# Pacing of the GpSimd indirect scatters that send routed token rows to the expert-sorted DRAM table

A Trainium2 kernel in raw Bass, reviewed for correctness before it was run.

## The reference

~~~python
import numpy as np
import jax
import jax.numpy as jnp
def _softmax(x, axis=-1):
    return jax.nn.softmax(x, axis=axis)
def _gelu(x):
    return jax.nn.gelu(x, approximate=True)
def _silu(x):
    return jax.nn.silu(x)
def _sigmoid(x):
    return jax.nn.sigmoid(x)
def _layernorm(x, axis=-1, eps=1e-05):
    m = jnp.mean(x, axis=axis, keepdims=True)
    v = jnp.var(x, axis=axis, keepdims=True)
    return (x - m) / jnp.sqrt(v + eps)
def _scatter_add(tgt, idx, src, axis=0):
    return tgt.at[idx].add(src)
def _segment_sum(src, seg, n):
    return jax.ops.segment_sum(src, seg, n)
kernel_name = 'mk_prb_d1_jaxref_r8_3d8673'
def setup_inputs(seed: int=0):
    np.random.seed(seed)
    _w = jnp.asarray
    def _L0_attn_setup():
        import jax, jax.numpy as jnp
        import numpy as np
        from jax import lax
        SPLIT = 8
        DIM = 16
        EPS = 1e-05
        def _branch(q, k, v, cw, cb, H_sp, W_sp, Hg, Wg):
            B, N, C = q.shape
            hd = C
            scale = hd ** (-0.5)
            wsz = H_sp * W_sp
            nh, nw = (Hg // H_sp, Wg // W_sp)
            def part(t):
                t = t.reshape(B, nh, H_sp, nw, W_sp, C).transpose(0, 1, 3, 2, 4, 5)
                return t.reshape(-1, wsz, 1, hd).transpose(0, 2, 1, 3)
            vimg = v.reshape(B, nh, H_sp, nw, W_sp, C).transpose(0, 1, 3, 5, 2, 4)
            vimg = vimg.reshape(-1, C, H_sp, W_sp)
            lepe = lax.conv_general_dilated(vimg, cw, (1, 1), [(1, 1), (1, 1)], dimension_numbers=('NCHW', 'OIHW', 'NCHW'), feature_group_count=C)
            lepe = lepe + cb[None, :, None, None]
            lepe = lepe.reshape(-1, 1, hd, wsz).transpose(0, 1, 3, 2)
            vw = vimg.reshape(-1, 1, hd, wsz).transpose(0, 1, 3, 2)
            attn = jax.nn.softmax(part(q) * scale @ jnp.swapaxes(part(k), -1, -2), axis=-1)
            out = attn @ vw + lepe
            out = out.transpose(0, 2, 1, 3).reshape(B, nh, nw, H_sp, W_sp, C)
            out = out.transpose(0, 1, 3, 2, 4, 5).reshape(B, N, C)
            return out
        key = jax.random.key(seed)
        ks = jax.random.split(key, 8)
        B, H, W = (8, 256, 256)
        d = DIM
        h = d // 2
        return {'x': jax.random.normal(ks[0], (B, H, W), jnp.float32), 'qkv_w': jax.random.normal(ks[1], (d, 3 * d), jnp.float32) * d ** (-0.5), 'conv_w0': jax.random.normal(ks[2], (h, 1, 3, 3), jnp.float32) * 0.3, 'conv_b0': jax.random.normal(ks[3], (h,), jnp.float32) * 0.02, 'conv_w1': jax.random.normal(ks[4], (h, 1, 3, 3), jnp.float32) * 0.3, 'conv_b1': jax.random.normal(ks[5], (h,), jnp.float32) * 0.02, 'proj_w': jax.random.normal(ks[6], (d, d), jnp.float32) * d ** (-0.5), 'proj_b': jax.random.normal(ks[7], (d,), jnp.float32) * 0.02, 'ln_w': jnp.ones((d,), jnp.float32), 'ln_b': jnp.zeros((d,), jnp.float32)}
    _L0_attn_in = _L0_attn_setup()
    def _L0_ffn_setup():
        import jax, jax.numpy as jnp
        import numpy as np
        H = 256
        I = 176
        E = 16
        G = 4
        TOPK_GROUP = 2
        TOP_K = 6
        N_SHARED = 2
        SCALE_FACTOR = 2.5
        B, S = (2, 256)
        def _gate(hs_flat, gate_weight, bias):
            T = hs_flat.shape[0]
            logits = hs_flat @ gate_weight.T
            scores = jax.nn.sigmoid(logits)
            scores_for_choice = scores + bias[None, :]
            gs = scores_for_choice.reshape(T, G, E // G)
            group_scores = jnp.sum(jax.lax.top_k(gs, 2)[0], axis=-1)
            _, group_idx = jax.lax.top_k(group_scores, TOPK_GROUP)
            group_mask = jnp.zeros((T, G), scores.dtype).at[jnp.arange(T)[:, None], group_idx].set(1.0)
            score_mask = jnp.repeat(group_mask, E // G, axis=1)
            tmp_scores = jnp.where(score_mask > 0, scores_for_choice, 0.0)
            _, topk_idx = jax.lax.top_k(tmp_scores, TOP_K)
            topk_weight = jnp.take_along_axis(scores, topk_idx, axis=1)
            topk_weight = topk_weight / (jnp.sum(topk_weight, axis=-1, keepdims=True) + 1e-20)
            topk_weight = topk_weight * SCALE_FACTOR
            return (topk_idx, topk_weight)
        key = jax.random.key(seed)
        ks = jax.random.split(key, 8)
        scale = 0.01
        SI = I * N_SHARED
        return {'hidden_states': jax.random.normal(ks[0], (B, S, H), jnp.float32), 'gate_weight': jax.random.uniform(ks[1], (E, H), jnp.float32, -0.05, 0.05), 'e_score_correction_bias': jnp.zeros((E,), jnp.float32), 'gate_proj': jax.random.normal(ks[2], (E, I, H), jnp.float32) * scale, 'up_proj': jax.random.normal(ks[3], (E, I, H), jnp.float32) * scale, 'down_proj': jax.random.normal(ks[4], (E, H, I), jnp.float32) * scale, 'shared_gate_w': jax.random.normal(ks[5], (SI, H), jnp.float32) * scale, 'shared_up_w': jax.random.normal(ks[6], (SI, H), jnp.float32) * scale, 'shared_down_w': jax.random.normal(ks[7], (H, SI), jnp.float32) * scale}
    _L0_ffn_in = _L0_ffn_setup()
    _d = {'L0_attn_x': _L0_attn_in['x'], 'L0_attn_qkv_w': _L0_attn_in['qkv_w'], 'L0_attn_conv_w0': _L0_attn_in['conv_w0'], 'L0_attn_conv_b0': _L0_attn_in['conv_b0'], 'L0_attn_conv_w1': _L0_attn_in['conv_w1'], 'L0_attn_conv_b1': _L0_attn_in['conv_b1'], 'L0_attn_proj_w': _L0_attn_in['proj_w'], 'L0_attn_proj_b': _L0_attn_in['proj_b'], 'L0_attn_ln_w': _L0_attn_in['ln_w'], 'L0_attn_ln_b': _L0_attn_in['ln_b'], 'L0_ffn_gate_weight': _L0_ffn_in['gate_weight'], 'L0_ffn_e_score_correction_bias': _L0_ffn_in['e_score_correction_bias'], 'L0_ffn_gate_proj': _L0_ffn_in['gate_proj'], 'L0_ffn_up_proj': _L0_ffn_in['up_proj'], 'L0_ffn_down_proj': _L0_ffn_in['down_proj'], 'L0_ffn_shared_gate_w': _L0_ffn_in['shared_gate_w'], 'L0_ffn_shared_up_w': _L0_ffn_in['shared_up_w'], 'L0_ffn_shared_down_w': _L0_ffn_in['shared_down_w']}
    _x0 = _d['L0_attn_x']
    _d['L0_attn_x'] = jax.random.normal(jax.random.fold_in(jax.random.key(seed), 1), (2, 1024, 256), dtype=_x0.dtype)
    del _x0
    return _d
def reference(L0_attn_x, L0_attn_qkv_w, L0_attn_conv_w0, L0_attn_conv_b0, L0_attn_conv_w1, L0_attn_conv_b1, L0_attn_proj_w, L0_attn_proj_b, L0_attn_ln_w, L0_attn_ln_b, L0_ffn_gate_weight, L0_ffn_e_score_correction_bias, L0_ffn_gate_proj, L0_ffn_up_proj, L0_ffn_down_proj, L0_ffn_shared_gate_w, L0_ffn_shared_up_w, L0_ffn_shared_down_w):
    def _L0_attn_ref(x, qkv_w, conv_w0, conv_b0, conv_w1, conv_b1, proj_w, proj_b, ln_w, ln_b):
        import jax, jax.numpy as jnp
        import numpy as np
        from jax import lax
        SPLIT = 8
        DIM = 16
        EPS = 1e-05
        def _branch(q, k, v, cw, cb, H_sp, W_sp, Hg, Wg):
            B, N, C = q.shape
            hd = C
            scale = hd ** (-0.5)
            wsz = H_sp * W_sp
            nh, nw = (Hg // H_sp, Wg // W_sp)
            def part(t):
                t = t.reshape(B, nh, H_sp, nw, W_sp, C).transpose(0, 1, 3, 2, 4, 5)
                return t.reshape(-1, wsz, 1, hd).transpose(0, 2, 1, 3)
            vimg = v.reshape(B, nh, H_sp, nw, W_sp, C).transpose(0, 1, 3, 5, 2, 4)
            vimg = vimg.reshape(-1, C, H_sp, W_sp)
            lepe = lax.conv_general_dilated(vimg, cw, (1, 1), [(1, 1), (1, 1)], dimension_numbers=('NCHW', 'OIHW', 'NCHW'), feature_group_count=C)
            lepe = lepe + cb[None, :, None, None]
            lepe = lepe.reshape(-1, 1, hd, wsz).transpose(0, 1, 3, 2)
            vw = vimg.reshape(-1, 1, hd, wsz).transpose(0, 1, 3, 2)
            attn = jax.nn.softmax(part(q) * scale @ jnp.swapaxes(part(k), -1, -2), axis=-1)
            out = attn @ vw + lepe
            out = out.transpose(0, 2, 1, 3).reshape(B, nh, nw, H_sp, W_sp, C)
            out = out.transpose(0, 1, 3, 2, 4, 5).reshape(B, N, C)
            return out
        B, H, W = x.shape
        Hg, Wg = (H // 4, W // 4)
        C = DIM
        tok = x.reshape(B, H * W // C, C)
        qkv = (tok @ qkv_w).reshape(B, -1, 3, C)
        q, k, v = (qkv[:, :, 0], qkv[:, :, 1], qkv[:, :, 2])
        h = C // 2
        x1 = _branch(q[..., :h], k[..., :h], v[..., :h], conv_w0, conv_b0, 1, SPLIT, Hg, Wg)
        x2 = _branch(q[..., h:], k[..., h:], v[..., h:], conv_w1, conv_b1, SPLIT, 1, Hg, Wg)
        att = jnp.concatenate([x1, x2], axis=-1) @ proj_w + proj_b
        mu = att.mean(-1, keepdims=True)
        var = ((att - mu) ** 2).mean(-1, keepdims=True)
        normed = (att - mu) * lax.rsqrt(var + EPS) * ln_w + ln_b
        tok = tok + normed
        return jnp.transpose(tok, (0, 2, 1)).reshape(B, H, W)
    def _L0_ffn_ref(hidden_states, gate_weight, e_score_correction_bias, gate_proj, up_proj, down_proj, shared_gate_w, shared_up_w, shared_down_w):
        import jax, jax.numpy as jnp
        import numpy as np
        H = 256
        I = 176
        E = 16
        G = 4
        TOPK_GROUP = 2
        TOP_K = 6
        N_SHARED = 2
        SCALE_FACTOR = 2.5
        B, S = (2, 256)
        def _gate(hs_flat, gate_weight, bias):
            T = hs_flat.shape[0]
            logits = hs_flat @ gate_weight.T
            scores = jax.nn.sigmoid(logits)
            scores_for_choice = scores + bias[None, :]
            gs = scores_for_choice.reshape(T, G, E // G)
            group_scores = jnp.sum(jax.lax.top_k(gs, 2)[0], axis=-1)
            _, group_idx = jax.lax.top_k(group_scores, TOPK_GROUP)
            group_mask = jnp.zeros((T, G), scores.dtype).at[jnp.arange(T)[:, None], group_idx].set(1.0)
            score_mask = jnp.repeat(group_mask, E // G, axis=1)
            tmp_scores = jnp.where(score_mask > 0, scores_for_choice, 0.0)
            _, topk_idx = jax.lax.top_k(tmp_scores, TOP_K)
            topk_weight = jnp.take_along_axis(scores, topk_idx, axis=1)
            topk_weight = topk_weight / (jnp.sum(topk_weight, axis=-1, keepdims=True) + 1e-20)
            topk_weight = topk_weight * SCALE_FACTOR
            return (topk_idx, topk_weight)
        b, s, h = hidden_states.shape
        hs = hidden_states.reshape(-1, h)
        T = hs.shape[0]
        topk_idx, topk_weight = _gate(hs, gate_weight, e_score_correction_bias)
        comb = jnp.zeros((T, E), hs.dtype).at[jnp.arange(T)[:, None], topk_idx].add(topk_weight)
        out = jnp.zeros_like(hs)
        for e in range(E):
            g = hs @ gate_proj[e].T
            u = hs @ up_proj[e].T
            inter = jax.nn.silu(g) * u
            out = out + comb[:, e:e + 1] * (inter @ down_proj[e].T)
        y = out.reshape(b, s, h)
        sg = hidden_states @ shared_gate_w.T
        su = hidden_states @ shared_up_w.T
        shared_out = jax.nn.silu(sg) * su @ shared_down_w.T
        return y + shared_out
    x = L0_attn_x
    xn = _layernorm(x, axis=-1)
    x = x + _L0_attn_ref(xn, L0_attn_qkv_w, L0_attn_conv_w0, L0_attn_conv_b0, L0_attn_conv_w1, L0_attn_conv_b1, L0_attn_proj_w, L0_attn_proj_b, L0_attn_ln_w, L0_attn_ln_b) + _L0_ffn_ref(xn, L0_ffn_gate_weight, L0_ffn_e_score_correction_bias, L0_ffn_gate_proj, L0_ffn_up_proj, L0_ffn_down_proj, L0_ffn_shared_gate_w, L0_ffn_shared_up_w, L0_ffn_shared_down_w)
    return x
_drawn_inputs = setup_inputs
def setup_inputs(seed=0):
    import zlib
    import numpy as np
    out = dict(_drawn_inputs(seed))
    spreads = {'L0_attn_ln_w': (1.0, 0.2),
     'L0_attn_ln_b': (0.0, 0.1),
     'L0_ffn_e_score_correction_bias': (0.0, 0.8)}
    factors = {'L0_attn_conv_b1': 3.861,
     'L0_attn_proj_b': 2.912,
     'L0_ffn_gate_weight': 8.0,
     'L0_ffn_gate_proj': 8.0,
     'L0_ffn_up_proj': 8.0,
     'L0_ffn_down_proj': 8.0,
     'L0_ffn_shared_gate_w': 8.0,
     'L0_ffn_shared_up_w': 8.0,
     'L0_ffn_shared_down_w': 8.0,
     'L0_attn_conv_b0': 3.847}
    for name, (base, spread) in spreads.items():
        noise = np.random.default_rng([zlib.crc32(name.encode()), seed]).standard_normal(out[name].shape)
        drawn = base * np.exp(spread * noise) if base else spread * noise
        out[name] = jnp.asarray(drawn.astype(out[name].dtype))
    for name, factor in factors.items():
        out[name] = (out[name] * factor).astype(out[name].dtype)
    return out
~~~

## The kernel before

This version passed the check below.

Parts that the change does not touch are left out, as marked.

~~~python
from contextlib import ExitStack
import concourse.bass as bass
from concourse import mybir
F32 = mybir.dt.float32
F32R = mybir.dt.float32r
I32 = mybir.dt.int32
ALU = mybir.AluOpType
ACT = mybir.ActivationFunctionType
AX = mybir.AxisListType
P = 128
B = 2
ROWS = 1024
H = 256
KT = H // P
T = B * ROWS
C = 16
TOK = H // C
WIN = 8
HD = C // 2
NE = 16
TOP = 6
I = 176
HALF = I // 2
SI = 2 * I
NBLK = 4
BT = T // NBLK
TILES = BT // P
SHARED = -(-SI // P)
UNITS = SHARED * NBLK
UP = 2 * KT * P
WTILE = UP + H
LN_EPS = 1e-5
COMBO = 3 * HD * P
NT = T * TOP // P + NE - 1
RT = NT + 1
KEEP = 8
REC = KT * 2 * I + 2 * H
XW = H + NE
RING = 7
BURST = 3
YRING = 4
WINDOW_OPS = (41, 41, 41, 41)
AHEAD = 18
MARKS = (5, 9, 12, 15, 16)
PARTS = 6
READY = {0: 0, MARKS[0] * TOP - NE + 1: 1, MARKS[1] * TOP - NE + 1: 2}
SENT = ((0, MARKS[0]), (MARKS[0], MARKS[1]), (MARKS[1], TOK))
DONE = {0: MARKS[1] * TOP + NE - 1, MARKS[1]: MARKS[2] * TOP + NE - 1, MARKS[2]: MARKS[3] * TOP + NE - 1, MARKS[3]: NT}
C_QKV, C_PROJ, C_GATE = 0, 3 * C, 4 * C
C_ROW = C_GATE + KT * NE
R_BIAS, R_LNW, R_LNB, R_PB, R_CW, R_CB = 0, NE, NE + C, NE + 2 * C, NE + 3 * C, NE + 3 * C + 6 * HD
CONSTS = C_ROW + R_CB + 1
WARM_UP = 16
VISITS = C // 2
PREFIX_AT, ROWS_AT = 1, 6
EARLY_UNITS = {3: 0, 5: 1}
QKV_JOBS = B * WIN * 2
EARLY_JOBS = QKV_JOBS // 2
FIRST_JOBS = 3
LO_POOL = 4
ROUTE_PLAN = {-1: 4, 0: 1, 1: 13, 2: 9, 3: 10, 4: 12, 5: 10, 6: 9, 7: 9}
HEADS_PLAN = {9: 2, 10: 2, 11: 2}
TAIL = NE - 2
XCHUNKS = ((0, 4), (4, 10), (10, 16))
OUT_CHUNKS = ((0, 4), (4, 8), (8, 12), (12, 15), (15, 16))
ATTX_AT = {37: ((0, 0),), 38: ((0, 1),), 39: ((0, 2),), 40: ((0, 3),), 41: ((1, 0),), 42: ((1, 1),), 43: ((1, 2),), 44: ((1, 3),),
           63: ((2, 0),), 64: ((2, 1),), 65: ((2, 2),), 66: ((2, 3),), 83: ((3, 0), (3, 1)), 84: ((3, 2), (3, 3))}
TRANSPOSES_AT = {47: (0,), 48: (1,), 49: (2,), 50: (3,), 51: (4,), 52: (5,), 53: (6,), 54: (7,),
                 86: (8, 9), 87: (10, 11), 88: (12, 13), 89: (14, 15)}
XN_AT = 87
PROJECTIONS_AT = {91 + j: (j,) for j in range(8)}
WEIGHTS_AT = 20
NORM_AT = 100
WIDE = 3
FETCHES = tuple((c, k) for c in range(0, TOK - 1, WIDE) for k in range(TOP))
BACK_RING = 3
LAST = TOK - 1
ADD_AT = {}
for _n in range(24):
    ADD_AT.setdefault(75 + 3 * _n // 2, []).append(_n)
def quota_until(t):
    return min(sum(WINDOW_OPS) - AHEAD, (36 * t + 19) // 20)
def attention_quota(t):
    return quota_until(t + 1) - quota_until(t)
def late_jobs(s):
    n = FIRST_JOBS + 2 * s
    return [i for i in (n, n + 1) if FIRST_JOBS <= i < EARLY_JOBS]
def on_vector(n):
    return n >= EARLY_JOBS and n % 4 == 3
def job(n):
    if n < EARLY_JOBS:
        return 0, n // 2, n % 2
    return 1, n % WIN, (n - EARLY_JOBS) // WIN
class Tally:
    def __init__(self):
        self.n = 0
    def add(self, k=1):
        self.n += k
    def value(self):
        return self.n
def build(nc, x, wall, wexp, consts, out):
    ctx = ExitStack()
    with ctx:
        cursor = [16512]
        def at(name, shape, dt=F32, offset=None):
            size = 4
            for n in shape[1:]:
                size *= n
            if offset is None:
                offset = cursor[0]
                cursor[0] += -(-size // 32) * 32
            return nc.alloc_sbuf_tensor_at(name, shape, dt, offset=offset)
        def sem(name):
            return ctx.enter_context(nc.semaphore(name))
        xn_dram = nc.dram_tensor("xn_dram", [T, H], F32).ap()
        xs_dram = nc.dram_tensor("xs_dram", [NT * P, XW], F32).ap()
        y_dram = nc.dram_tensor("y_dram", [NT * P, H], F32).ap()
        yacc = at("yacc", [P, TOK * H])
        prod = at("prod", [P, 2, HD * P])
        sc = at("sc", [P, HD * P])
        cst = at("cst", [P, CONSTS])
        ident = at("ident", [P, P])
        mask8 = at("mask8", [P, WIN])
        stats = at("stats", [P, TOK, 6])
        mv = at("mv", [P, TOK, 2])
        rstd = at("rstd", [P, TOK])
        expo = at("expo", [P, 8])
        idle = at("idle", [P, 1])
        gw = at("gw", [P, KT, 2 * NE], F32R)
        lane_f = at("lane_f", [P, 1])
        slot_i = at("slot_i", [P, KEEP * TOK], I32)
        w_row = at("w_row", [1, RT], I32)
        e_row = at("e_row", [1, RT], I32)
        blk_hi = at("blk_hi", [P, 3 * C * WIN], F32R)
        blk_lo = at("blk_lo", [P, 3 * C * WIN], F32R)
        q_at = cursor[0]
        qkv = at("qkv", [P, 2 * B * COMBO])
        after_q, cursor[0] = cursor[0], q_at + 2 * COMBO * 4
        raw_at = cursor[0]
        raw = at("raw", [P, SHARED, WTILE])
        w_lo = at("w_lo", [P, SHARED, WTILE], F32R, raw_at)
        w_hi = at("w_hi", [P, SHARED, WTILE], F32R)
        in_hi = at("in_hi", [P, 2, BT], F32R)
        zrow = at("zrow", [P, XW])
        assert cursor[0] <= after_q, cursor[0] - after_q
        cursor[0] = after_q
        xrow = at("xrow", [P, C * XW])
        t_at = cursor[0]
        xT_hi = at("xT_hi", [P, KT, T], F32R)
        xT_lo = at("xT_lo", [P, KT, T], F32R)
        after_t, cursor[0] = cursor[0], t_at
        xg = at("xg", [P, RING, XW])
        assert cursor[0] <= t_at + T * 4
        cursor[0] = t_at + T * 4
        y_s = at("y_s", [P, YRING, H])
        pblk = at("pblk", [P, P])
        prow = at("prow", [2, P], F32R)
        ones = at("ones", [2, P], F32R)
        mx = at("mx", [P, 2, P])
        assert cursor[0] <= t_at + 2 * T * 4
        cursor[0] = t_at + 2 * T * 4
        xgT = at("xgT", [P, 2, KT * P])
        gate_s = at("gate_s", [P, 2, I])
        inter_s = at("inter_s", [P, 2, I])
        interT = at("interT", [HALF, 2, 2 * P])
        gat = at("gat", [P, BACK_RING, WIDE * H])
        assert cursor[0] <= after_t, cursor[0] - after_t
        cursor[0] = after_t
        wrec_at = cursor[0]
        wrec = at("wrec", [P, NE * REC])
        after_w, cursor[0] = cursor[0], wrec_at + TAIL * REC * 4
        sil_at = cursor[0]
        sil = at("sil", [P, 2, BT])
        in_lo = at("in_lo", [P, 2, BT], F32R, sil_at)
        tri = at("tri", [P, P], F32R)
        all1 = at("all1", [P, P], F32R)
        selm = at("selm", [P, (TOK + len(MARKS)) * NE], F32R)
        ediag = at("ediag", [P, P], F32R)
        whole = at("whole", [P, (len(MARKS) + 1) * NE], I32)
        begins = at("begins", [P, 5, (PARTS + 1) * NE])
        assert cursor[0] <= after_w, cursor[0] - after_w
        cursor[0] = after_w
        assert cursor[0] <= 229344, cursor[0]
        guA = [ctx.enter_context(nc.psum_tensor(f"gate{i}", [P, BT], F32)) for i in range(2)]
        guB = [ctx.enter_context(nc.psum_tensor(f"up{i}", [P, BT], F32)) for i in range(2)]
        ps_y = ctx.enter_context(nc.psum_tensor("ps_y", [P, TILES * H], F32))
        misc = [ctx.enter_context(nc.psum_tensor(f"misc{i}", [P, 512], F32)) for i in range(2)]
        x_in = [sem(f"x_in{i}") for i in range(len(XCHUNKS))]
        cst_in, xn_out, fill_out = sem("cst_in"), sem("xn_out"), sem("fill_out")
        xn_in, out_sp, out_act, w_in, tail_in = sem("xn_in"), sem("out_sp"), sem("out_act"), sem("w_in"), sem("tail_in")
        raw_in = [sem(f"raw_in{i}") for i in range(SHARED)]
        sent = [sem(f"sent{i}") for i in range(len(SENT))]
        xg_in = [sem(f"xg_in{i}") for i in range(RING)]
        put = [sem(f"put{i}") for i in range(YRING)]
        got = [sem(f"got{i}") for i in range(BACK_RING)]
        added = sem("added")
        got_last = [sem(f"got_last{k}") for k in range(TOP)]
        masks, zeros, gen, stat = sem("masks"), sem("zeros"), sem("gen"), sem("stat")
        rstd_ok, shift_ok, xn_ok = sem("rstd_ok"), sem("shift_ok"), sem("xn_ok")
        proj_ok, gw_ok, blk_ok, tp, hi_ok, lo_ok = sem("proj_ok"), sem("gw_ok"), sem("blk_ok"), sem("tp"), sem("hi_ok"), sem("lo_ok")
        logit_ps, sig_in, sig_ok = sem("logit_ps"), sem("sig_in"), sem("sig_ok")
        qkv_ps, qkv_ok, qkv_odd = sem("qkv_ps"), sem("qkv_ok"), sem("qkv_odd")
        tables, tri_ok, sel_ok, prefix_ps, ediag_ok, erow_ps, rows_ok = (
            sem("tables"), sem("tri_ok"), sem("sel_ok"), sem("prefix_ps"), sem("ediag_ok"), sem("erow_ps"), sem("rows_ok"))
        slots_ok, weights_ok, norm_ok = sem("slots_ok"), sem("weights_ok"), sem("norm_ok")
        wsplit_hi, wsplit_lo = sem("wsplit_hi"), sem("wsplit_lo")
        g_ps, u_ps, sil_ok, m_ok, ihi_ok, ilo_ok, ilo_dve = (
            sem("g_ps"), sem("u_ps"), sem("sil_ok"), sem("m_ok"), sem("ihi_ok"), sem("ilo_ok"), sem("ilo_dve"))
        d_ok, y_ok = sem("d_ok"), sem("y_ok")
        xt_ps, xt_sb, gu_ps, gate_ok, mid_ok, it_ps, it_sb, yt_ps, y_sb = (
            sem("xt_ps"), sem("xt_sb"), sem("gu_ps"), sem("gate_ok"), sem("mid_ok"), sem("it_ps"), sem("it_sb"),
            sem("yt_ps"), sem("y_sb"))
        step, sub_ok, exp_ok, att_ok, attx_ok = sem("step"), sem("sub_ok"), sem("exp_ok"), sem("att_ok"), sem("attx_ok")
        at_ps, at_sb, z_ps, z_sb, sq_ok = sem("at_ps"), sem("at_sb"), sem("z_ps"), sem("z_sb"), sem("sq_ok")
        var_ok, dev_ok, fin_ok = sem("var_ok"), sem("dev_ok"), sem("fin_ok")
        row = cst[:, C_ROW:CONSTS]
        seg = sc[:, HD * P // 2:HD * P // 2 + TOK * NE]
        xw = xrow[:, :].rearrange("p (c w) -> p c w", w=XW)
        attT = qkv[:, 0:4096].rearrange("p (m h r) -> p m h r", h=2, m=16)
        Z = qkv[:, 4096:8192]
        xn2 = qkv[:, 8192:12288]
        SC, VAL, PAIR, GS, GR, BEAT, EIGHT, SUM, ONE, TWO = 0, 256, 512, 896, 960, 1024, 1280, 1408, 1536, 1792
        MORE, SAME, COUNT = 512, 768, 1024
        prodf = prod[:, :, :].rearrange("p a b -> p (a b)")
        def area(a, n):
            return prodf[:, a:a + n]
        def ce(a):
            return area(a, 256).rearrange("p (c e) -> p c e", e=NE)
        def lane_runs():
            return [(slice(32 * a + b, 32 * a + 32, 2), b, slice(a, 64, 4)) for a in range(4) for b in range(B)]
        def by_lane(table, b, r):
            return table[ROWS * b:ROWS * (b + 1), :].rearrange("(c r) w -> r c w", c=C)[r]
        def bank(n):
            return (misc[1][:, :], ps_y[:, 0:2 * H], ps_y[:, 2 * H:4 * H])[n % 3]
        def job_bank(n):
            if FIRST_JOBS <= n < EARLY_JOBS:
                return misc[1][:, :]
            if n < FIRST_JOBS:
                return (misc[1][:, :], ps_y[:, 0:2 * H], ps_y[:, 2 * H:4 * H])[n]
            return (misc[1][:, :], misc[0][:, :], ps_y[:, 0:2 * H], ps_y[:, 2 * H:4 * H])[n % 4]
        def qkv_home(bt, i, jh, br):
            c0 = (bt * 2 + br) * COMBO
            home = qkv[:, c0:c0 + COMBO].rearrange("p (t d k) -> p t d k", t=3, d=HD)
            if br == 0:
                return home[:, :, :, i * 16 + jh * 8:i * 16 + jh * 8 + 8]
            return home.rearrange("p t d (j i) -> p i t d j", i=WIN)[:, i, :, :, jh * 8:jh * 8 + 8]
        def load_x(engine, n, b_of):
            c0, c1 = XCHUNKS[n]
            for run, b, r in lane_runs():
                if b == b_of:
                    engine.dma_start(yacc[run, c0 * H:c1 * H].rearrange("p (c w) -> p c w", w=H),
                                     x[b].rearrange("(c r) w -> r c w", c=C)[r, c0:c1, :]).then_inc(x_in[n], 16)
        def store_out(engine, i, b, done):
            c0, c1 = OUT_CHUNKS[i]
            engine.wait_ge(norm_ok, c0 // TILES + 1)
            if c1 <= LAST:
                engine.wait_ge(added, -(-c1 // WIDE) * TOP)
            else:
                engine.wait_ge(fin_ok, 1)
            for run, b_of, r in lane_runs():
                if b_of == b:
                    engine.dma_start(out[b].rearrange("(c r) w -> r c w", c=C)[r, c0:c1, :],
                                     yacc[run, c0 * H:c1 * H].rearrange("p (c w) -> p c w", w=H)).then_inc(done, 16)
        block = ctx.enter_context(nc.Block())
        @block.sync
        def _(sp):
            for n in range(len(XCHUNKS)):
                load_x(sp, n, 0)
                if n == 0:
                    sp.dma_start(raw[:, 0, :], wall[0]).then_inc(raw_in[0], 16)
                if n == 1:
                    sp.dma_start(cst[:, :], consts).then_inc(cst_in, 16)
            for m in (1, 2):
                sp.dma_start(raw[:, m, :], wall[m]).then_inc(raw_in[m], 16)
            sp.wait_ge(zeros, 1)
            sp.dma_start(xs_dram.rearrange("(t p) w -> p t w", p=P), zrow[:, :].unsqueeze(1).to_broadcast([P, NT, XW])
                         ).then_inc(fill_out, 16)
            sp.dma_start(wrec[:, 0:TAIL * REC], wexp[:, 0:TAIL * REC]).then_inc(w_in, 16)
            sp.wait_ge(xn_ok, C)
            for run, b, r in lane_runs():
                sp.dma_start(by_lane(xn_dram, b, r), xw[run, :, 0:H]).then_inc(xn_out, 16)
            sp.wait_ge(d_ok, UNITS)
            sp.wait_ge(erow_ps, 1)
            sp.wait_ge(rows_ok, 2)
            sp.wait_ge(weights_ok, 1)
            sp.wait_ge(m_ok, UNITS)
            sp.dma_start(wrec[:, TAIL * REC:], wexp[:, TAIL * REC:]).then_inc(tail_in, 16)
            sp.wait_ge(qkv_ps, QKV_JOBS - WIN)
            def load_tile(t):
                if t in READY:
                    first, last = SENT[READY[t]]
                    sp.wait_ge(sent[READY[t]], 16 * TOP * (last - first))
                if t >= RING:
                    sp.wait_ge(mid_ok, t - RING + 1)
                sp.dma_start(xg[:, t % RING, :], xs_dram[t * P:(t + 1) * P, :]).then_inc(xg_in[t % RING], 16)
            def store_tile(t):
                sp.wait_ge(y_sb, t + 1)
                sp.dma_start(y_dram[t * P:(t + 1) * P, :], y_s[:, t % YRING, :]).then_inc(put[t % YRING], 16)
            for t in range(RING):
                load_tile(t)
            for t in range(NT + 2):
                if t + RING < NT:
                    load_tile(t + RING)
                if t >= 2:
                    store_tile(t - 2)
                if t in (XN_AT, XN_AT + 1):
                    sp.wait_ge(attx_ok, 16)
                    sp.wait_ge(xn_out, 16 * 8)
                    for run, b, r in lane_runs()[t - XN_AT::2]:
                        sp.dma_start(xn2[run, :], xn_dram[ROWS * b:ROWS * (b + 1), :].rearrange("(k m) w -> k (m w)", m=TOK)[r]
                                     ).then_inc(xn_in, 16)
            for i in range(len(OUT_CHUNKS)):
                store_out(sp, i, 0, out_sp)
            sp.wait_ge(out_sp, 16 * 4 * len(OUT_CHUNKS))
            for i in range(YRING):
                sp.wait_ge(put[i], 16 * len(range(i, NT, YRING)))
        @block.gpsimd
        def _(pool):
            nc.gpsimd.memset(ident[:, :], 0.0).then_inc(gen, 1)
            nc.gpsimd.memset(mask8[:, :], 1.0).then_inc(gen, 1)
            nc.gpsimd.memset(expo[:, :], -0.5).then_inc(gen, 1)
            nc.gpsimd.memset(zrow[:, :], 0.0).then_inc(zeros, 1)
            pool.wait_ge(gen, 3)
            nc.gpsimd.affine_select(out=ident[:, :], in_=ident[:, :], compare_op=ALU.not_equal, fill=1.0, base=0,
                                    pattern=[[-1, P]], channel_multiplier=1).then_inc(masks, 1)
            nc.gpsimd.affine_select(out=mask8[:, :], in_=mask8[:, :], compare_op=ALU.is_ge, fill=0.0, base=0,
                                    pattern=[[-C, WIN]], channel_multiplier=1).then_inc(gen, 1)
            pool.wait_ge(gen, 4)
            nc.gpsimd.affine_select(out=mask8[:, :], in_=mask8[:, :], compare_op=ALU.is_ge, fill=0.0, base=C - 1,
                                    pattern=[[C, WIN]], channel_multiplier=-1).then_inc(masks, 1)
            def power(q):
                c0, c1 = XCHUNKS[q]
                pool.wait_ge(stat, q + 1)
                nc.gpsimd.tensor_tensor(rstd[:, c0:c1], mv[:, c0:c1, 1], expo[:, 0:c1 - c0], ALU.pow).then_inc(rstd_ok, 1)
                pool.wait_ge(rstd_ok, q + 1)
                nc.gpsimd.tensor_tensor(mv[:, c0:c1, 0], mv[:, c0:c1, 0], rstd[:, c0:c1], ALU.mult).then_inc(shift_ok, 1)
            def split_lo(m):
                pool.wait_ge(wsplit_hi, m + 1)
                nc.gpsimd.tensor_tensor(w_lo[:, m, :], raw[:, m, :], w_hi[:, m, :].bitcast(F32), ALU.subtract
                                        ).then_inc(wsplit_lo, 1)
            def split_hi(m):
                pool.wait_ge(raw_in[m], 16)
                nc.gpsimd.tensor_copy(w_hi[:, m, :], raw[:, m, :]).then_inc(wsplit_hi, 1)
            def lo(u):
                pool.wait_ge(ihi_ok, u + 1)
                nc.gpsimd.tensor_tensor(in_lo[:, u % 2, :], sil[:, u % 2, :], in_hi[:, u % 2, :].bitcast(F32), ALU.subtract
                                        ).then_inc(ilo_ok, 1)
            nc.gpsimd.memset(prod[:, 1, 0:P], 1.0).then_inc(gen, 1)
            nc.gpsimd.memset(seg[:, :], 1.0).then_inc(gen, 1)
            nc.gpsimd.iota(lane_f[:, :], [[0, 1]], base=0, channel_multiplier=1,
                           allow_small_or_imprecise_dtypes=True).then_inc(tables, 1)
            pool.wait_ge(gen, 6)
            nc.gpsimd.affine_select(out=prod[:, 1, P:2 * P], in_=prod[:, 1, 0:P], compare_op=ALU.is_ge, fill=0.0, base=-1,
                                    pattern=[[1, P]], channel_multiplier=-1).then_inc(tables, 1)
            nc.gpsimd.memset(seg[:, :].rearrange("p (c e) -> p c e", e=NE)[:, :, 0:1], 0.0).then_inc(tables, 1)
            for q in range(len(XCHUNKS)):
                power(q)
            split_lo(0)
            for m in range(1, SHARED):
                split_hi(m)
                split_lo(m)
            for u in range(LO_POOL):
                lo(u)
            pool.wait_ge(fill_out, 16)
            pool.wait_ge(xn_ok, C)
            pool.wait_ge(weights_ok, 1)
            for g, (first, last) in enumerate(SENT):
                for c in range(first, last):
                    if c % 4 == 0:
                        pool.wait_ge(slots_ok, c // 4 + 1)
                    for k in range(TOP):
                        n = (c - first) * TOP + k
                        if n and n % BURST == 0:
                            pool.wait_ge(sent[g], 16 * n)
                        o = c * KEEP + k
                        nc.gpsimd.indirect_dma_start(xs_dram, bass.IndirectOffsetOnAxis(slot_i[:, o:o + 1], 0), xw[:, c, :], None
                                                     ).then_inc(sent[g], 16)
            def stored(c):
                for i in range(YRING):
                    pool.wait_ge(put[i], 16 * len(range(i, DONE[c], YRING)))
            for n, (first, k) in enumerate(FETCHES):
                if k == 0 and first in DONE:
                    stored(first)
                if n >= BACK_RING:
                    pool.wait_ge(added, n - BACK_RING + 1)
                for c in range(first, first + WIDE):
                    o, place = c * KEEP + k, (c - first) * H
                    nc.gpsimd.indirect_dma_start(gat[:, n % BACK_RING, place:place + H], None,
                                                 y_dram[0:DONE[max(d for d in DONE if d <= first)] * P, :],
                                                 bass.IndirectOffsetOnAxis(slot_i[:, o:o + 1], 0)).then_inc(got[n % BACK_RING], 16)
            stored(LAST)
            for k in range(TOP):
                if k % WIDE == 0:
                    pool.wait_ge(added, len(FETCHES) - BACK_RING + 1 + k // WIDE)
                o, place = LAST * KEEP + k, k % WIDE * H
                nc.gpsimd.indirect_dma_start(gat[:, k // WIDE, place:place + H], None, y_dram,
                                             bass.IndirectOffsetOnAxis(slot_i[:, o:o + 1], 0)).then_inc(got_last[k], 16)
        @block.scalar
        def _(act):
            def split_hi(m):
                act.wait_ge(raw_in[m], 16)
                nc.scalar.activation(w_hi[:, m, :], raw[:, m, :], ACT.Copy).then_inc(wsplit_hi, 1)
            def norm(n):
                act.wait_ge(shift_ok, [q for q in range(len(XCHUNKS)) if XCHUNKS[q][0] <= 2 * n][-1] + 1)
                for c in (2 * n, 2 * n + 1):
                    nc.scalar.activation(xw[:, c, 0:H], yacc[:, c * H:(c + 1) * H], ACT.Identity, bias=mv[:, c, 0:1],
                                         scale=rstd[:, c:c + 1]).then_inc(xn_ok, 1)
            def high(n):
                act.wait_ge(tp, n + 1)
                nc.scalar.activation(xT_hi[:, :, 2 * n * P:(2 * n + 2) * P].rearrange("p k (c l) -> p c k l", c=2),
                                     bank(n).rearrange("p (c k l) -> p c k l", c=2, k=KT), ACT.Copy).then_inc(hi_ok, 1)
            def qkv_store(n):
                bt, i, jh = job(n)
                act.wait_ge(qkv_ps, n + 1)
                src = job_bank(n)[:, 0:3 * C * WIN].rearrange("p (t r d j) -> p r t d j", t=3, r=2, j=WIN)
                for br in range(2):
                    last = nc.scalar.activation(qkv_home(bt, i, jh, br), src[:, br], ACT.Copy)
                last.then_inc(qkv_ok, 1)
            def exponentials(b):
                act.wait_ge(sub_ok, b + 1)
                nc.scalar.activation(sc[:, :], sc[:, :], ACT.Exp, scale=HD ** -0.5).then_inc(exp_ok, 1)
            def silu(u):
                act.wait_ge(g_ps, u + 1)
                if u >= 2:
                    act.wait_ge(d_ok, u - 1)
                nc.scalar.activation(sil[:, u % 2, :], guA[u % 2][:, :], ACT.Silu).then_inc(sil_ok, 1)
            def hi(u):
                if u >= 2:
                    act.wait_ge(d_ok, u - 1)
                act.wait_ge(m_ok, u + 1)
                nc.scalar.activation(in_hi[:, u % 2, :], sil[:, u % 2, :], ACT.Copy).then_inc(ihi_ok, 1)
            load_x(act, 0, 1)
            act.wait_ge(zeros, 1)
            nc.scalar.activation(idle[:, :], zrow[:, 0:1], ACT.Copy)
            for n in range(1, len(XCHUNKS)):
                load_x(act, n, 1)
            norm(0)
            norm(1)
            high(0)
            split_hi(0)
            for n in range(2, VISITS):
                norm(n)
                high(n - 1)
            high(VISITS - 1)
            act.wait_ge(sig_in, 1)
            nc.scalar.activation(area(SC, 256), area(SC, 256), ACT.Sigmoid).then_inc(sig_ok, 1)
            for u in range(UNITS):
                for n in late_jobs(u - 2)[:1]:
                    qkv_store(n)
                silu(u)
                if u:
                    hi(u - 1)
                for n in range(FIRST_JOBS) if u == 1 else late_jobs(u - 2)[1:]:
                    qkv_store(n)
            hi(UNITS - 1)
            act.wait_ge(d_ok, UNITS)
            act.wait_ge(fill_out, 16)
            act.wait_ge(rows_ok, 2)
            for n in range(EARLY_JOBS, QKV_JOBS):
                if not on_vector(n):
                    qkv_store(n)
                if n == EXP_BEHIND:
                    exponentials(0)
            def columns(t):
                act.wait_ge(xt_ps, t + 1)
                nc.scalar.activation(xgT[:, t % 2, :], guB[t % 2][:, 0:H], ACT.Copy).then_inc(xt_sb, 1)
            def gate(t):
                act.wait_ge(gu_ps, t + 1)
                if t >= 2:
                    act.wait_ge(mid_ok, t - 1)
                nc.scalar.activation(gate_s[:, t % 2, :], guA[t % 2][:, 0:I], ACT.Silu).then_inc(gate_ok, 1)
            def middle(t):
                act.wait_ge(it_ps, t + 1)
                nc.scalar.activation(interT[:, t % 2, :], ps_y[0:HALF, t % 2 * 2 * H + H:(t % 2 + 1) * 2 * H], ACT.Copy).then_inc(it_sb, 1)
            def result(t):
                act.wait_ge(yt_ps, t + 1)
                if t >= YRING:
                    act.wait_ge(put[t % YRING], 16 * (t // YRING))
                elif t == 0:
                    act.wait_ge(qkv_ps, QKV_JOBS)
                nc.scalar.activation(y_s[:, t % YRING, :], ps_y[:, t % 2 * 2 * H:t % 2 * 2 * H + H], ACT.Copy).then_inc(y_sb, 1)
            def late_step(t):
                for b, piece in ATTX_AT.get(t, ()):
                    bt, br = divmod(b, 2)
                    if (b, piece) == (0, 0):
                        act.wait_ge(xn_out, 16 * 8)
                        for g, (first, last) in enumerate(SENT):
                            act.wait_ge(sent[g], 16 * TOP * (last - first))
                    act.wait_ge(att_ok, b + 1)
                    src = qkv[:, b * COMBO:b * COMBO + HD * P]
                    dst = xrow[:, bt * 2048:(bt + 1) * 2048].rearrange("p (i j r d) -> p r d i j", i=WIN, j=16, r=2)[:, br]
                    if br == 0:
                        src = src.rearrange("p (d i j) -> p d i j", d=HD, i=WIN)
                    else:
                        src = src.rearrange("p (d j i) -> p d i j", d=HD, i=WIN)
                    some = slice(2 * piece, 2 * piece + 2)
                    nc.scalar.activation(dst[:, some], src[:, some], ACT.Copy).then_inc(attx_ok, 1)
                for j in TRANSPOSES_AT.get(t, ()):
                    bt, i = divmod(j, WIN)
                    act.wait_ge(at_ps, j + 1)
                    for l in range(2):
                        src = misc[j % 2][:, 0:2 * P].rearrange("p (h c a l) -> p l h c a", h=2, a=4, l=2)[:, l]
                        dst = qkv[:, 0:4096].rearrange("p (v a h l e c b) -> p v e b l h c a", v=4, a=4, h=2, l=2, e=2, b=B
                                                       )[:, i % 4, i // 4, bt, l]
                        last_copy = nc.scalar.activation(dst, src, ACT.Identity, bias=row[:, R_CB:R_CB + 1])
                    last_copy.then_inc(at_sb, 1)
                if t == NORM_AT:
                    act.wait_ge(var_ok, 1)
                    nc.scalar.activation(prod[:, 0, 0:2 * P], mx[:, :, :].rearrange("p h t -> p (h t)"), ACT.Sqrt).then_inc(dev_ok, 1)
                for j in PROJECTIONS_AT.get(t, ()):
                    act.wait_ge(z_ps, j + 1)
                    nc.scalar.activation(xrow[:, j * 512:(j + 1) * 512], misc[j % 2][:, :], ACT.Square).then_inc(sq_ok, 1)
            act.wait_ge(qkv_ps, QKV_JOBS - WIN)
            act.wait_ge(d_ok, UNITS)
            columns(0)
            columns(1)
            for t in range(NT + 2):
                if t >= 2:
                    middle(t - 2)
                if t < NT:
                    gate(t)
                if t >= 2:
                    result(t - 2)
                if t + 2 < NT:
                    columns(t + 2)
                if t in EXP_AT:
                    exponentials(EXP_AT[t])
                late_step(t)
            for i in range(len(OUT_CHUNKS)):
                store_out(act, i, 1, out_act)
            act.wait_ge(out_act, 16 * 4 * len(OUT_CHUNKS))
        @block.tensor
        def _(pe):
            pe.wait_ge(masks, 1)
            for _ in range(WARM_UP):
                nc.tensor.matmul(guA[0][:, 0:P], ident[:, :], ident[:, :], start=True, stop=True)
            def transposes(n):
                if n >= 3:
                    pe.wait_ge(lo_ok, n - 2)
                pe.wait_ge(xn_ok, 2 * n + 2)
                for i in range(2):
                    for k in range(KT):
                        o = (i * KT + k) * P
                        last = nc.tensor.transpose(bank(n)[:, o:o + P], xw[:, 2 * n + i, k * P:(k + 1) * P], ident[:, :])
                last.then_inc(tp, 1)
            def gate_logits(n):
                pe.wait_ge(lo_ok, n + 1)
                pe.wait_ge(gw_ok, 1)
                for c in (2 * n, 2 * n + 1):
# ... lines 550 to 594 left out
            def gate_up(u, between):
# ... lines 596 to 600 left out
                for a, (ps, done) in enumerate(((guA[u % 2], g_ps), (guB[u % 2], u_ps))):
                    for k in range(KT):
                        w0 = (a * KT + k) * P
                        for q, (ws, xs) in enumerate(((w_hi, xT_hi), (w_hi, xT_lo), (w_lo, xT_hi))):
                            last = nc.tensor.matmul(ps[:, :], ws[:, tile, w0:w0 + P], xs[:, k, b * BT:(b + 1) * BT],
                                                    start=(k == 0 and q == 0), stop=(k == KT - 1 and q == 2))
                    last.then_inc(done, 1)
                    if a == 0:
                        for n in late_jobs(between)[:1]:
                            qkv_job(n)
            def down(u):
                tile, b = u % SHARED, u // SHARED
                first, final = tile == 0, tile == SHARED - 1
                if first and b:
                    pe.wait_ge(y_ok, b)
                if u == 0:
# ... lines 617 to 622 left out
                for t in range(TILES):
                    for q, (xs, ws) in enumerate(((in_hi, w_hi), (in_hi, w_lo), (in_lo, w_hi))):
                        last = nc.tensor.matmul(ps_y[:, t * H:(t + 1) * H], xs[:, u % 2, t * P:(t + 1) * P],
                                                ws[:, tile, UP:WTILE], start=(first and q == 0 and t % 2 == 0),
                                                stop=(final and q == 2), skip_group_check=True)
                last.then_inc(d_ok, 1)
            for n in range(VISITS):
# ... lines 630 to 731 left out
        def _(dve):
# ... lines 733 to 1149 left out
            for u in range(-1, UNITS):
                if u >= 0:
                    mult(u)
                if u % SHARED == 1 and u > 1:
                    y_sum(u // SHARED - 1)
                for _ in range(ROUTE_PLAN.get(u, 0)):
# ... lines 1156 to 1165 left out
            for i in range(AHEAD - sum(HEADS_PLAN.values())):
                if i % 2 == 0 and i < EARLY_JOBS // 2:
                    qkv_store(EARLY_JOBS + 4 * (i // 2) + 3)
                next(heads)
# ... lines 1170 to 1194 left out
EXP_BEHIND = 28
EXP_AT = {next(t for t in range(NT) if quota_until(t) >= sum(WINDOW_OPS[:b]) + 17 - AHEAD): b for b in range(1, 2 * B)}
def kernel(**inputs):
# ... lines 1198 to 1219 left out
    bias = np.tile(np.concatenate([a["L0_attn_conv_b0"], a["L0_attn_conv_b1"]]), WIN)[:, None]
    gate = a["L0_ffn_gate_weight"].T.reshape(KT, P, NE).transpose(1, 0, 2).reshape(P, KT * NE)
    consts = np.ascontiguousarray(np.concatenate(
        [np.tile(a["L0_attn_qkv_w"], (WIN, 1)), np.tile(a["L0_attn_proj_w"], (WIN, 1)), gate,
# ... lines 1224 to 1226 left out
    args = [nc.dram_tensor(k, v.shape, mybir.dt.from_np(v.dtype), kind="ExternalInput").ap() for k, v in arrays.items()]
    o = nc.dram_tensor("out", (B, ROWS, H), F32, kind="ExternalOutput").ap()
# ... lines 1229 to 1232 left out
~~~

## The change

The routed rows of `xw` are scattered to `xs_dram` by one indirect DMA per token column and expert choice, issued from GpSimd. The former pacing issued three and then drained all of them, which left the queue empty at every third step. The new pacing is a sliding window: from the third scatter of a group on, GpSimd waits until the count allows all but one of those issued to be complete. The queue should then hold about two scatters and never run dry, with the same totals in `sent[g]` for the readers.

~~~diff
--- before.py
+++ after.py
@@ -36,9 +36,8 @@
 KEEP = 8
 REC = KT * 2 * I + 2 * H
 XW = H + NE
 RING = 7
-BURST = 3
 YRING = 4
 WINDOW_OPS = (41, 41, 41, 41)
 AHEAD = 18
 MARKS = (5, 9, 12, 15, 16)
@@ -369,10 +368,10 @@
                     if c % 4 == 0:
                         pool.wait_ge(slots_ok, c // 4 + 1)
                     for k in range(TOP):
                         n = (c - first) * TOP + k
-                        if n and n % BURST == 0:
-                            pool.wait_ge(sent[g], 16 * n)
+                        if n >= 2:
+                            pool.wait_ge(sent[g], 16 * (n - 1))
                         o = c * KEEP + k
                         nc.gpsimd.indirect_dma_start(xs_dram, bass.IndirectOffsetOnAxis(slot_i[:, o:o + 1], 0), xw[:, c, :], None
                                                      ).then_inc(sent[g], 16)
             def stored(c):
~~~

## The check

The check is the build for the chip, then a run in the instruction-level simulator with its race detector on. The run must end, and the outputs must be finite and agree with the reference within bounds. The ways it can end:

A. it passes
B. a data race: two accesses to the same memory (SBUF, PSUM or DRAM) that nothing orders, a PSUM bank conflict among them
C. a semaphore race: a wait that different increments can meet, or an increment or clear that is not ordered with a wait and can change what the wait sees
D. deadlock or hang: instructions wait on each other for ever, whether the build finds the cycle, the simulator stops, or the run times out
E. NaN or inf turns up in an output or on the way
F. wrong values: finite, but they differ from the reference by more than the check allows
G. a read of memory that was never written or still holds another tile's data, or an access out of bounds
H. the build refuses the kernel: no space, an operand or instruction that the hardware rules do not allow, or a check of the builder such as low-precision accumulation
I. the chip stops the program with an error

## The review, before the run

The change removes `BURST` and replaces one wait in the GpSimd scatter loop. No address, shape or arithmetic moves, so the risk lies in `sent[g]` and in which scatters overlap.

**Counts.** `SENT` is (0,5), (5,9), (9,16), so the groups issue 30, 24 and 42 scatters, each adding 16. The finals are 480, 384 and 672. SyncE's `load_tile` and ScalarE's `late_step` wait for exactly `16 * TOP * (last - first)`, the full total. Only one set of increments meets those waits.

**Deadlock.** Before scatter `n`, GpSimd has issued `n` of the group and asks for `16 * (n - 1)`. At the end of group 2 this is 640, with 656 already issued. Every wait can be satisfied, and `slots_ok` is unchanged.

**Which increments meet the new wait.** The old wait fired at n = 3, 6, 9, ... and asked for `16 * n`, everything issued so far. It could pass only when all of them had landed.

The new wait at n = 2 asks for 16, with scatters 0 and 1 both in flight on `sent[g]`. Scatter 0 alone gives 16, and so does scatter 1 alone. On the chip, 8 engine completions from each would also reach 16.

At n = 3 the wait is for 32. Scatters 0, 1 and 2 have been issued, and the n = 2 wait did not establish which of 0 and 1 finished. Any two of the three meet it. The ambiguity recurs at every trip to the end of each group.

The DMA page of the Trainium skill says DMAs on one queue do not complete in order. It describes this case: two in-flight DMAs on one semaphore, where a partial count can be met by the later one. Nothing in the loop orders scatter `n-1` after scatter `n-2`.

**Does anything depend on the ambiguous wait?** No data does. `xw[:, c, :]` is not rewritten until `late_step` has waited for all three totals. `xs_dram` is read only after the group total. A wrong pass would only loosen the pacing, so wrong values are unlikely. A check on semaphores themselves need not care that the consumer is only a throttle.

**How the rest of the kernel treats this.** `got_last` has six semaphores for six gathers on the same GpSimd queue. `xg_in`, `put` and `got` are rings with a semaphore per slot, and `raw_in` has one per tile. `xn_out` and `out_sp` are awaited at their full totals. In the code shown, no other wait asks for part of what is in flight on one DMA semaphore.

**Overlap of scatters.** Pairs such as (2,3), formerly separated by a drain, may now overlap. Each (token, k) has its own slot, so destination rows are disjoint. The old bursts already overlapped scatters into `xs_dram`, also across group boundaries, and passed. The zero fill is ordered by `pool.wait_ge(fill_out, 16)`.

**Queue depth.** By design at most two scatters of a group are outstanding, against three before, so descriptor space is not at more risk.

**Other memory.** `slot_i` is ordered by `slots_ok`. Gathers into `gat` keep their `put` and `added` waits. PSUM, SBUF placement and numerics are untouched. No use of `BURST` remains in the code shown, and the omitted parts are mostly other engines' work.

**Least trust:** `pool.wait_ge(sent[g], 16 * (n - 1))` with two scatters outstanding on `sent[g]`. It would be safe only if the checker regards completions on the GpSimd queue as ordered. Alternating two semaphores, each waited at its full issued count, would keep the window without ambiguity.

Chances: A 24%, B 3%, C 68%, D 1%, E 0.5%, F 1%, G 0.5%, H 1.5%, I 0.5%.

Forecast: C

## The result

The version failed with a semaphore race.

~~~text
SemaphoreRace: Pool (I-682) waits for semaphore $114 sent0 >= 16, which can be met by Pool (I-676) (incremented it to 16) and also by Pool (I-679) (incremented it to 32): on hardware the wait may pass after either.
~~~

## The repair

A later version passed the same check. Against the failing version:

~~~diff
--- before.py
+++ after.py
@@ -182,19 +182,19 @@
         assert cursor[0] <= 229344, cursor[0]
         guA = [ctx.enter_context(nc.psum_tensor(f"gate{i}", [P, BT], F32)) for i in range(2)]
         guB = [ctx.enter_context(nc.psum_tensor(f"up{i}", [P, BT], F32)) for i in range(2)]
         ps_y = ctx.enter_context(nc.psum_tensor("ps_y", [P, TILES * H], F32))
         misc = [ctx.enter_context(nc.psum_tensor(f"misc{i}", [P, 512], F32)) for i in range(2)]
         x_in = [sem(f"x_in{i}") for i in range(len(XCHUNKS))]
         cst_in, xn_out, fill_out = sem("cst_in"), sem("xn_out"), sem("fill_out")
         xn_in, out_sp, out_act, w_in, tail_in = sem("xn_in"), sem("out_sp"), sem("out_act"), sem("w_in"), sem("tail_in")
         raw_in = [sem(f"raw_in{i}") for i in range(SHARED)]
-        sent = [sem(f"sent{i}") for i in range(len(SENT))]
+        sent = [[sem(f"sent{i}_{j}") for j in range(2)] for i in range(len(SENT))]
         xg_in = [sem(f"xg_in{i}") for i in range(RING)]
         put = [sem(f"put{i}") for i in range(YRING)]
         got = [sem(f"got{i}") for i in range(BACK_RING)]
         added = sem("added")
         got_last = [sem(f"got_last{k}") for k in range(TOP)]
         masks, zeros, gen, stat = sem("masks"), sem("zeros"), sem("gen"), sem("stat")
         rstd_ok, shift_ok, xn_ok = sem("rstd_ok"), sem("shift_ok"), sem("xn_ok")
         proj_ok, gw_ok, blk_ok, tp, hi_ok, lo_ok = sem("proj_ok"), sem("gw_ok"), sem("blk_ok"), sem("tp"), sem("hi_ok"), sem("lo_ok")
         logit_ps, sig_in, sig_ok = sem("logit_ps"), sem("sig_in"), sem("sig_ok")
@@ -282,19 +282,20 @@
             sp.wait_ge(erow_ps, 1)
             sp.wait_ge(rows_ok, 2)
             sp.wait_ge(weights_ok, 1)
             sp.wait_ge(m_ok, UNITS)
             sp.dma_start(wrec[:, TAIL * REC:], wexp[:, TAIL * REC:]).then_inc(tail_in, 16)
             sp.wait_ge(qkv_ps, QKV_JOBS - WIN)
             def load_tile(t):
                 if t in READY:
                     first, last = SENT[READY[t]]
-                    sp.wait_ge(sent[READY[t]], 16 * TOP * (last - first))
+                    for half in sent[READY[t]]:
+                        sp.wait_ge(half, 8 * TOP * (last - first))
                 if t >= RING:
                     sp.wait_ge(mid_ok, t - RING + 1)
                 sp.dma_start(xg[:, t % RING, :], xs_dram[t * P:(t + 1) * P, :]).then_inc(xg_in[t % RING], 16)
             def store_tile(t):
                 sp.wait_ge(y_sb, t + 1)
                 sp.dma_start(y_dram[t * P:(t + 1) * P, :], y_s[:, t % YRING, :]).then_inc(put[t % YRING], 16)
             for t in range(RING):
                 load_tile(t)
             for t in range(NT + 2):
@@ -364,22 +365,22 @@
             pool.wait_ge(xn_ok, C)
             pool.wait_ge(weights_ok, 1)
             for g, (first, last) in enumerate(SENT):
                 for c in range(first, last):
                     if c % 4 == 0:
                         pool.wait_ge(slots_ok, c // 4 + 1)
                     for k in range(TOP):
                         n = (c - first) * TOP + k
                         if n >= 2:
-                            pool.wait_ge(sent[g], 16 * (n - 1))
+                            pool.wait_ge(sent[g][n % 2], 16 * (n // 2))
                         o = c * KEEP + k
                         nc.gpsimd.indirect_dma_start(xs_dram, bass.IndirectOffsetOnAxis(slot_i[:, o:o + 1], 0), xw[:, c, :], None
-                                                     ).then_inc(sent[g], 16)
+                                                     ).then_inc(sent[g][n % 2], 16)
             def stored(c):
                 for i in range(YRING):
                     pool.wait_ge(put[i], 16 * len(range(i, DONE[c], YRING)))
             for n, (first, k) in enumerate(FETCHES):
                 if k == 0 and first in DONE:
                     stored(first)
                 if n >= BACK_RING:
                     pool.wait_ge(added, n - BACK_RING + 1)
                 for c in range(first, first + WIDE):
@@ -478,19 +479,20 @@
                 elif t == 0:
                     act.wait_ge(qkv_ps, QKV_JOBS)
                 nc.scalar.activation(y_s[:, t % YRING, :], ps_y[:, t % 2 * 2 * H:t % 2 * 2 * H + H], ACT.Copy).then_inc(y_sb, 1)
             def late_step(t):
                 for b, piece in ATTX_AT.get(t, ()):
                     bt, br = divmod(b, 2)
                     if (b, piece) == (0, 0):
                         act.wait_ge(xn_out, 16 * 8)
                         for g, (first, last) in enumerate(SENT):
-                            act.wait_ge(sent[g], 16 * TOP * (last - first))
+                            for half in sent[g]:
+                                act.wait_ge(half, 8 * TOP * (last - first))
                     act.wait_ge(att_ok, b + 1)
                     src = qkv[:, b * COMBO:b * COMBO + HD * P]
                     dst = xrow[:, bt * 2048:(bt + 1) * 2048].rearrange("p (i j r d) -> p r d i j", i=WIN, j=16, r=2)[:, br]
                     if br == 0:
                         src = src.rearrange("p (d i j) -> p d i j", d=HD, i=WIN)
                     else:
                         src = src.rearrange("p (d j i) -> p d i j", d=HD, i=WIN)
                     some = slice(2 * piece, 2 * piece + 2)
                     nc.scalar.activation(dst[:, some], src[:, some], ACT.Copy).then_inc(attx_ok, 1)
~~~

## Why

**The fault.** The cause is the pair of changed lines in the GpSimd scatter loop, `if n >= 2:` and `pool.wait_ge(sent[g], 16 * (n - 1))`. The loop then issues a scatter that ends in `.then_inc(sent[g], 16)`. Every scatter of group `g` increments that one semaphore. The wait asks for one scatter fewer than the number already issued, so at least two scatters can be in flight while a partial total is awaited.

**The trip in the message.** The message names `sent0 >= 16`. In group 0 the awaited value is `16 * (n - 1)`, and this equals 16 only at n = 2, which is c = 0, k = 2. It is the first wait the changed line issues.

Before it, scatters n = 0 and n = 1 were issued with no wait on `sent[0]` between them. They are the only increments so far, so I-676 and I-679 are those two. In the simulated order the first brings the semaphore to 16 and the second to 32. Nothing in the kernel orders their completions, so the check counts either one alone as able to give the 16 that I-682 waits for. That is the reported race.

The same arithmetic recurs at n = 3, where any two of three scatters give 32, and so on through all three groups. The report covers only the first.

**Why the earlier version passed.** It waited at n = 3, 6, 9, ... for `16 * n`, the sum of everything issued so far in the group. Only one set of increments can meet such a wait.

**What the repair does.** The declaration becomes two semaphores per group. The scatter increments `sent[g][n % 2]`, and the wait becomes `pool.wait_ge(sent[g][n % 2], 16 * (n // 2))`. Those three lines remove the fault.

Before scatter n, exactly `n // 2` earlier scatters have the same parity: n = 2 has one (0), n = 3 has one (1), n = 4 has two (0 and 2). Each wait therefore asks for everything issued so far on its own semaphore, and that includes scatter n-2. Scatter n-1 is on the other semaphore and cannot contribute.

This is a cure and does not merely silence the check. The wait now states which scatter has finished, and at most two scatters of a group are in flight.

**Lines that only follow.** In `load_tile` and `late_step` the readers now wait on both halves for `8 * TOP * (last - first)`. The groups hold 30, 24 and 42 scatters, all even, so each half receives 15, 12 or 21 increments of 16. That is 240, 192 and 336, exactly the awaited values. The old reader waits at the full totals were not ambiguous; they change only because the semaphore was split.

**What is not settled.** No run shows whether the pacing has any effect on speed. No run lets the ambiguous wait pass after the "wrong" scatter, so whether that would alter any output was not run.

## On a chip

The ambiguity is real on a chip: the Trainium skill's page on DMA bandwidth and descriptors says that two DMAs in flight on one semaphore can fill each other's count, because each DMA's increment of 16 is made of single steps from engines that finish independently. By the code shown it would only loosen the pacing, because the readers of `xs_dram` and the overwriting of `xw` wait for the full totals of `sent`, so wrong data is not to be expected here. Nothing shown measures this.

## The review in hindsight

The review chose the right letter and placed the fault correctly. The deciding step was counting what is in flight at the first new wait: "The new wait at n = 2 asks for 16, with scatters 0 and 1 both in flight on `sent[g]`. Scatter 0 alone gives 16, and so does scatter 1 alone." The tool message says just this. The review also kept apart two questions, whether data depends on the wait and whether the wait itself is ambiguous, and did not let the harmless answer to the first settle the second. Its suggested alternation of two semaphores is the form of the repair.

One step is too strong: "By design at most two scatters of a group are outstanding". By the review's own remark that 8 completions from each of two scatters make 16, the wait at n = 2 can pass with scatters 0 and 1 both unfinished. Issuing scatter 2 then leaves three. What the wait bounds is 32 outstanding increments, against 48 before. It does not bound how these spread over scatters and engines, so the conclusion about descriptor space does not follow from the count alone.

## What to carry to other kernels

When a drain of all issued DMAs is loosened into a sliding window, list for each wait every DMA in flight on that semaphore, and ask whether more than one subset of them can reach the awaited value. A wait that asks for everything issued so far on its semaphore, where nothing more can be issued on that semaphore before the wait has passed, can be met by only one set of increments. Here a window of two took two semaphores used in rotation. After splitting a semaphore, recount the totals its readers wait for. The check refused this ambiguous wait although, by the code shown, it serves only as a throttle.
